# A change to a kernel

A Trainium2 kernel in raw Bass. Each change is traced through the code before it is run; then its result is given, and at the end why.

## The inputs

From the reference program:

~~~python
kernel_name = 'mk_gnn_resnorm_d4_gnn_r32_0ad430'
~~~

The reference program's inputs, by name, type and shape:

~~~text
x: float32 [3125, 128]
src: int32 [53125]
dst: int32 [53125]
edge_attr_20: float32 [53125, 20]
edge_attr_64: float32 [53125, 64]
edge_weight: float32 [53125]
L0_gnn_eps: float32 [4]
L0_gnn_W1: float32 [4, 32, 128]
L0_gnn_b1: float32 [4, 32]
L0_gnn_g1: float32 [4, 32]
L0_gnn_bt1: float32 [4, 32]
L0_gnn_W2: float32 [4, 32, 32]
L0_gnn_b2: float32 [4, 32]
L0_gnn_g2: float32 [4, 32]
L0_gnn_bt2: float32 [4, 32]
L0_gnn_W3: float32 [4, 128, 32]
L0_gnn_b3: float32 [4, 128]
L1_gnn_W1: float32 [128, 320]
L1_gnn_b1: float32 [128]
L1_gnn_W2: float32 [128, 128]
L1_gnn_b2: float32 [128]
L1_gnn_U1: float32 [128, 256]
L1_gnn_c1: float32 [128]
L1_gnn_U2: float32 [128, 128]
L1_gnn_c2: float32 [128]
L2_gnn_W1: float32 [3, 128, 256]
L2_gnn_W2: float32 [3, 256, 128]
L2_gnn_gamma: float32 [3, 256]
L2_gnn_beta: float32 [3, 256]
L2_gnn_t: float32 [3]
L3_gnn_W_in: float32 [128, 128]
L3_gnn_b_in: float32 [128]
L3_gnn_W_f: float32 [128, 20]
L3_gnn_b_f: float32 [128]
L3_gnn_W_out: float32 [128, 128]
L3_gnn_b_out: float32 [128]
~~~

## The kernel

This version passes the check below. Parts that the changes do not touch are left out, as marked.

~~~python
import numpy as np
import concourse.bass as bass
import concourse.mybir as mybir
from contextlib import ExitStack
F32, BF16, F16 = mybir.dt.float32, mybir.dt.bfloat16, mybir.dt.float16
I32, I16 = mybir.dt.int32, mybir.dt.int16
ALU = mybir.AluOpType
ACT = mybir.ActivationFunctionType
AX = mybir.AxisListType
N = 3125
E = 53125
D = 128
# ... lines 13 to 28 left out
PIECES = [(j, j * PW, min(PW, N - j * PW)) for j in range((N + PW - 1) // PW)]
# ... lines 30 to 32 left out
GL, GH = 4, 32
FE, FR = 64, 20
ROW = 24
ONE_C, RCUT_C, DST_C, SRC_C = 20, 21, 22, 23
AL, AH = 3, 256
# ... lines 38 to 43 left out
EW, PAIR = 128, 2
PAIRS = -(-E // (PAIR * EW))
TP = PAIRS // 2
MW = 64
MT = -(-N // MW)
VISITS = PAIRS + MT - 1
KB, RING, LAG = 3, 4, 2
EDGE_VISITS, SLOTS, DEPTH = PAIRS + NT - 1, 8, 4
assert PAIRS == 2 * TP and VISITS == 256 and EDGE_VISITS % 8 == 0 and N - (MT - 1) * MW < MW
RW = 6
class Steps:
    def __init__(self, eng, sem, base=0, apart=False):
        self.eng, self.sem, self.base, self.n, self.apart = eng, sem, base, 0, apart
# ... lines 57 to 63 left out
    def __init__(self, region, at=0, end=None):
        self.region, self.at, self.end = region, at, end or region.shape[1]
# ... lines 66 to 71 left out
def build(nc, a, out):
    ctx = ExitStack()
    with ctx, nc.allow_non_contiguous_dma(reason="small columns"):
        used, held = {}, []
        def sem(name):
            used[name] = used.get(name, 0) + 1
            held.append(nc.alloc_semaphore(f"{name}_{used[name]}"))
            return held[-1]
# ... lines 80 to 86 left out
        work = ctx.enter_context(nc.sbuf_tensor("work", [128, 4 * N], F32))
# ... lines 88 to 91 left out
        ps = ctx.enter_context(nc.psum_tensor("ps", [128, 8, 512], F32))
        T = [work[:, k * N:(k + 1) * N] for k in range(4)]
# ... lines 94 to 99 left out
        x_kept = nc.dram_tensor("x_kept", (D, N), F32, kind="Internal").ap()
# ... lines 101 to 122 left out
def prepare(G, keep):
    nc, a, sem, work, ranges, ident, ps = (G[k] for k in ("nc", "a", "sem", "work", "ranges", "ident", "ps"))
# ... lines 125 to 134 left out
    place, earlier, chosen, hot = ([o_(P, n, dt) for _ in range(2)] for n, dt in (
        (NC + 1, F32), (NC + 1, F32), (NC, F32), (NC, BF16)))
# ... lines 137 to 148 left out
    before, rest = w_(P, P, BF16), w_(P, P, BF16)
    ident16 = ident[:, :].bitcast(BF16).rearrange("p (c t) -> p c t", t=2)[0:CR, 0:CR, 1]
    s_rows, s_load, s_const, s_v = sem("rows_loaded"), sem("sources_loaded"), sem("constants_ready"), sem("vector_step")
# ... lines 152 to 158 left out
    with nc.Block() as block:
        @block.sync
        def _(eng):
            eng.dma_start(dst_i, a["dst"].rearrange("(r c) -> r c", r=CR)).then_inc(s_rows, 16)
            eng.dma_start(src_i, a["src"].rearrange("(r c) -> r c", r=CR)).then_inc(s_rows, 16)
# ... lines 164 to 168 left out
        def _(eng):
            imprecise = dict(allow_small_or_imprecise_dtypes=True)
            step = Steps(eng, s_p)
            for out, size in ((lo, 0), (up, 1)):
                eng.iota(out, pattern=[[WN, NW]], base=WN * size, channel_multiplier=0,
                         **imprecise).then_inc(s_const, 1)
            eng.iota(chunk_id, pattern=[[1, CJ]], base=1, channel_multiplier=CJ, **imprecise).then_inc(s_const, 1)
            eng.iota(bin_id, pattern=[[1, NB]], base=0, channel_multiplier=0, **imprecise).then_inc(s_const, 1)
            eng.iota(base_w, pattern=[[WBASE, NW]], base=0, channel_multiplier=0, **imprecise).then_inc(s_const, 1)
            eng.iota(win_id, pattern=[[1, NW + 1]], base=0, channel_multiplier=0, **imprecise).then_inc(s_const, 1)
            eng.memset(ident[:, :], 0.0)
            eng.memset(rest, 1.0).then_inc(s_const, 1)
            step(eng.memset(before, 1.0))
            eng.affine_select(out=ident[:, :], in_=ident[:, :], compare_op=ALU.not_equal, fill=1.0, base=0,
                              pattern=[[-1, 128]], channel_multiplier=1).then_inc(s_const, 1)
            eng.affine_select(out=before, in_=before, compare_op=ALU.is_gt, fill=0.0, base=0,
                              pattern=[[1, P]], channel_multiplier=-1)
            eng.affine_select(out=rest, in_=rest, compare_op=ALU.is_ge, fill=0.0, base=0,
                              pattern=[[-1, P]], channel_multiplier=1).then_inc(s_const, 1)
# ... lines 188 to 199 left out
        def _(eng):
            for b, h in MOVES:
                eng.wait_ge(s_moved, h + 1)
                eng.activation(low_v[:, h * HALF:(h + 1) * HALF], ps[0:P, b + 2, 0:HALF], ACT.Copy).then_inc(s_out, 1)
            eng.activation(low_c[:, 0:NC].rearrange("p (r j) -> p r j", j=CJ),
                           ps[0:P, 1, 0:NC].rearrange("p (j r) -> p r j", j=CJ), ACT.Copy).then_inc(s_out, 1)
            with eng.Fori(0, NB // 2) as i:
                for k in range(2):
                    eng.wait_ge(s_rank, i * 2 + k + 1)
                    eng.activation(earlier[k][:, 0:NC], ps[0:P, 2 * k, 0:NC], ACT.Copy).then_inc(s_early, 1)
        @block.tensor
        def _(eng):
            eng.wait_ge(s_const, 9)
# ... lines 213 to 220 left out
            for b, h in MOVES:
                for j in range(CJ):
                    at = (CJ - 1 - j) * NW + h * HALF
                    for part, bank in ((win16, b), (code16, b), (low16, b + 2)):
                        ins = eng.matmul(ps[0:P, bank, 0:HALF], part[:, j * P:(j + 1) * P], pick[:, at:at + HALF],
                                         start=j == 0 and part is not code16,
                                         stop=j == CJ - 1 and part is not win16, skip_group_check=True)
# ... lines 228 to 236 left out
        def _(eng):
# ... lines 238 to 241 left out
            eng.wait_ge(s_rows, 32)
# ... lines 243 to 247 left out
            eng.wait_ge(s_const, 9)
            step(eng.tensor_scalar(chunk_rev, chunk_id, -1.0, float(NC + 1), ALU.mult, ALU.add))
            h3, g3 = (x[:, 0:NKEY * CJ].rearrange("p (w j) -> p w j", j=CJ) for x in (hit, hit2))
            lo3, up3 = (x.unsqueeze(2).to_broadcast([CR, NKEY, CJ]) for x in (lo, up))
            mn3, mx3 = (cmm[:, k * CJ:(k + 1) * CJ].unsqueeze(1).to_broadcast([CR, NKEY, CJ]) for k in (0, 1))
            id3, rv3 = (x.unsqueeze(1).to_broadcast([CR, NKEY, CJ]) for x in (chunk_id, chunk_rev))
# ... lines 254 to 282 left out
            step(eng.tensor_tensor(g3, chunk_id.unsqueeze(2).to_broadcast([CR, CJ, NW]),
                                   reach.unsqueeze(1).to_broadcast([CR, CJ, NW]), ALU.is_gt))
            step(eng.tensor_reduce(of_win, g3, axis=AX.X, op=ALU.add))
            step(eng.tensor_tensor(gx, win_id.unsqueeze(1).to_broadcast([CR, CJ, NW + 1]),
                                   of_win.unsqueeze(2).to_broadcast([CR, CJ, NW + 1]), ALU.is_equal))
            step(eng.tensor_tensor(hx, gx, ahead.unsqueeze(1).to_broadcast([CR, CJ, NW + 1]), ALU.mult))
# ... lines 289 to 301 left out
            for b, h in MOVES:
                eng.tensor_tensor(key_v[:, h * HALF:(h + 1) * HALF].rearrange("p (v w) -> p v w", w=NW),
                                  ps[0:P, b, 0:HALF].rearrange("p (v w) -> p v w", w=NW),
                                  base_w.unsqueeze(1).to_broadcast([P, F // 2, NW]), ALU.subtract)
# ... lines 306 to 337 left out
def adjacency(G, keep):
    nc, sem, work, ps, adj_all, adj, places, over_d = (
        G[k] for k in ("nc", "sem", "work", "ps", "adj_all", "adj", "places", "over_d"))
# ... lines 341 to 348 left out
    s_const, s_code, s_used, s_kept = sem("constants_ready"), sem("hots_ready"), sem("hots_used"), sem("window_kept")
# ... lines 350 to 360 left out
    with nc.Block() as block:
# ... lines 362 to 367 left out
        def _(eng):
            imprecise = dict(allow_small_or_imprecise_dtypes=True)
            eng.iota(code, pattern=[[1, WCOLS]], base=0, channel_multiplier=0, **imprecise).then_inc(s_const, 1)
            eng.iota(base_w, pattern=[[WBASE, NW]], base=0, channel_multiplier=0, **imprecise).then_inc(s_const, 1)
            eng.memset(adj_all[:, NT * N:NT * N + WN - 5], 0.0).then_inc(s_const, 1)
            eng.iota(low_iota, pattern=[[1, P]], base=0, channel_multiplier=0, **imprecise).then_inc(s_const, 1)
        @block.vector
        def _(eng):
            eng.wait_ge(s_const, 4)
            def body(g, parity, n):
                for k in range(n):
                    eng.wait_ge(s_used, g * GV + k * F + F)
                    at = low3[:, :, bass.ds(g * WG + k, 1)]
                    eng.tensor_tensor(lows[k].rearrange("p (v c) -> p v c", c=P),
                                      low_iota.unsqueeze(1).to_broadcast([P, F, P]), at.to_broadcast([P, F, P]),
# ... lines 383 to 387 left out
            eng.wait_ge(s_kept, NW + 2 * WG)
# ... lines 389 to 406 left out
        def _(eng):
            for _ in range(2 * WG):
                eng.nop(nofuse=True).then_inc(s_kept, 1)
            def body(g, parity, n):
                for k in range(n):
# ... lines 412 to 415 left out
                    eng.activation(out, ps[0:P, parity * WG + k, 0:WCOLS].rearrange("p (s c) -> p s c", c=WN)[:, :, 0:cols],
                                   ACT.Copy).then_inc(s_kept, 1)
            groups(eng, body)
        @block.tensor
        def _(eng):
            for _ in range(GV):
                eng.nop(nofuse=True).then_inc(s_used, 1)
            def body(g, parity, n):
                for k in range(n):
                    eng.wait_ge(s_kept, g * WG + k + 1)
# ... lines 426 to 435 left out
def gin(G):
    nc, a, sem, small, ident, ps, adj, T = (G[k] for k in ("nc", "a", "sem", "small", "ident", "ps", "adj", "T"))
    s_ = Words(small)
    w1, w2, w3 = s_(D, GL * GH), s_(GH, GL * GH), s_(GH, GL * D)
# ... lines 440 to 450 left out
    X, S, zb, h = T[1], T[2], T[3][0:GH, :], T[2][0:GH, :]
# ... lines 452 to 460 left out
    with nc.Block() as block:
        @block.sync
        def _(eng):
            for dst, src in ((T[0], a["x"]), (w1, a["gin_w1"]), (w2, a["gin_w2"]), (w3, a["gin_w3"]),
                             (b3, a["gin_b3"]),
                             (eps, a["gin_eps"].rearrange("(o l) -> o l", o=1).to_broadcast([D, GL]))):
                eng.dma_start(dst, src).then_inc(s_load, 16)
            for i, name in enumerate(("b1", "g1", "bt1", "b2", "g2", "bt2")):
                eng.dma_start(vec[:, i * GL:(i + 1) * GL], a["gin_" + name]).then_inc(s_load, 16)
        @block.vector
        def _(eng):
# ... lines 472 to 484 left out
            with eng.Fori(0, GL) as l:
# ... lines 486 to 488 left out
                eng.tensor_copy(w1l, w1[:, bass.ds(l * GH, GH)])
                eng.tensor_scalar(w1e, w1[:, bass.ds(l * GH, GH)], eps[:, bass.ds(l, 1)], None, ALU.mult)
                eng.tensor_copy(w2l, w2[:, bass.ds(l * GH, GH)])
# ... lines 492 to 524 left out
        def _(eng):
            eng.wait_ge(s_load, 192)
            for j in ACT_P:
                _, c0, cw = PIECES[j]
                eng.activation(X[:, c0:c0 + cw], T[0][:, c0:c0 + cw], ACT.Copy).then_inc(s_xa, 1)
            with eng.Fori(0, GL) as l:
                for b, s0, s1 in halves:
                    eng.wait_ge(s_y, l * 2 + b + 1)
                    eng.activation(parts[:, s0:s1, 0:GH],
                                   ps[0:P, b, 0:(s1 - s0) * GH].rearrange("p (s c) -> p s c", c=GH),
                                   ACT.Copy).then_inc(s_hi, 1)
                for j in ACT_P:
                    _, c0, cw = PIECES[j]
                    eng.wait_ge(s_sum, l * NP + j + 1)
                    eng.activation(S[0:YW - 1, c0:c0 + cw], ps[0:YW - 1, j, 0:cw], ACT.Copy).then_inc(s_sa, 1)
# ... lines 540 to 555 left out
        def _(eng):
            eng.wait_ge(s_merge, 1)
            with eng.Fori(0, GL) as l:
# ... lines 559 to 567 left out
                def tile(s, start, last):
                    for j, c0, cw in PIECES:
# ... lines 570 to 574 left out
                        ins = eng.matmul(ps[0:YW - 1, j, 0:cw], w, m, start=start, stop=last, skip_group_check=True)
# ... lines 576 to 595 left out
def mlp_first(G):
    a, small = G["a"], G["small"]
    s_ = Words(small, PAIR * PAIRS)
    hot_all = s_(EW, 2 * PAIR * MW)
    s_(TP, VISITS)
    done = s_(1, PAIRS, I32)
# ... lines 602 to 604 left out
    loads = ((wa, a["mlp_w1a"]), (wb, a["mlp_w1b"]), (last, e3.rearrange("(p j) e -> p (j e)", j=2)),
             (done, e3.rearrange("g e -> e g")))
    return dict(hot_all=hot_all, done=done, last=last, wa=wa, wb=wb, loads=loads, at=s_.at)
def layernorm(G, save_degree=False, fetch=None, early=None):
    nc, sem, small, ident, ps, T, deg_row = (G[k] for k in ("nc", "sem", "small", "ident", "ps", "T", "deg_row"))
# ... lines 610 to 613 left out
    s_const, s_z, s_mean, s_d, s_sq = (sem(n) for n in ("constants_ready", "residual_added", "mean_ready",
                                                        "centred", "squared"))
    s_var, s_sd, s_inv, s_spread, s_deg = (sem(n) for n in ("variance_ready", "deviation_ready", "inverted",
# ... lines 617 to 619 left out
    with nc.Block() as block:
        @block.sync
        def _(eng):
            if early:
                for dst, src in early["loads"]:
                    eng.dma_start(dst, src).then_inc(s_early, 16)
                eng.wait_ge(s_early, 16 * len(early["loads"]))
            if save_degree:
                eng.dma_start(deg_row[:, :], T[2][3 * GH:3 * GH + 1, :]).then_inc(s_deg, 16)
                eng.wait_ge(s_deg, 16)
# ... lines 630 to 633 left out
        def _(eng):
            eng.memset(epsc, EPS_LN)
            eng.memset(ones, 1.0 / D).then_inc(s_const, 1)
            for j, c0, cw in PIECES:
                eng.tensor_tensor(z[:, c0:c0 + cw], T[0][:, c0:c0 + cw], z[:, c0:c0 + cw], ALU.add).then_inc(s_z, 1)
            if save_degree:
                eng.wait_ge(s_deg, 16)
# ... lines 641 to 645 left out
            for g, tiles in groups:
                c0, c1 = tiles[0] * P, (tiles[-1] + 1) * P
                eng.wait_ge(s_spread, g + 1)
                eng.tensor_tensor(T[0][:, c0:c1], d[:, c0:c1], ps[:, g, 0:c1 - c0], ALU.mult)
        @block.tensor
        def _(eng):
            eng.wait_ge(s_const, 1)
# ... lines 653 to 661 left out
            for g, tiles in groups:
                for i, s in enumerate(tiles):
                    ins = eng.matmul(ps[:, g, i * P:(i + 1) * P], inv[:, s:s + 1].to_broadcast([P, D]),
# ... lines 665 to 667 left out
        def _(eng):
# ... lines 669 to 673 left out
            eng.wait_ge(s_const, 1)
            eng.wait_ge(s_var, 1)
            eng.activation(inv, ps[0:P, 7, 0:NT], ACT.Sqrt, bias=epsc[0:P, :]).then_inc(s_sd, 1)
def edge_mlp(G, first):
    nc, a, sem, work, small, ident, ps, T, p_rows, deg_row, x_kept, pay = (
        G[k] for k in ("nc", "a", "sem", "work", "small", "ident", "ps", "T", "p_rows", "deg_row", "x_kept", "pay"))
    x = T[0]
    groups = [(g, range(4 * g, min(NT, 4 * g + 4))) for g in reversed(range((NT + 3) // 4))]
    quads = [(g, range(4 * g, min(MT, 4 * g + 4))) for g in reversed(range((MT + 3) // 4))]
    NGR, NQ = len(groups), len(quads)
# ... lines 684 to 688 left out
    node, iota = l_(MW, 1), l_(EW, MW)
    QW_AT, R_AT = 4 * N - MT * MW - MT * D, 4 * N - MT * MW
    assert l_.at <= QW_AT
    qw = work[:, QW_AT:R_AT]
    qw3 = qw.rearrange("p (w c) -> p w c", c=D)
    R = work[:, R_AT:4 * N]
    stage = {g: work[0:P, R_AT + 512 * g:R_AT + 512 * g + len(t) * D] for g, t in groups[1:]}
    stage[NGR - 1] = pay[0:P, 0:D]
    HELD = 8
    h_ = Words(work, QW_AT + 2 * D, QW_AT + HELD * D)
# ... lines 699 to 701 left out
    hot_all, done, last, wa, wb = (first[k] for k in ("hot_all", "done", "last", "wa", "wb"))
    hot = [hot_all[:, b * PAIR * MW:(b + 1) * PAIR * MW] for b in range(2)]
    b1 = hot_all[0:MW, 0:D]
    iota_v = Words(small, PAIR * PAIRS + 2 * PAIR * MW)(TP, VISITS)
    visit = iota_v[0:1, :].bitcast(I32)
    done_f = done.bitcast(F32)
# ... lines 708 to 712 left out
    SUM = [ps[:, 4 + b, 0:MW] for b in range(2)]
    PASSED = ps[0:EW, 3, 0:VISITS]
    s_b1, s_kept, s_src, s_dst = (sem(n) for n in ("bias_loaded", "x_kept", "sources_loaded", "targets_loaded"))
    s_const, s_place, s_qw, s_w1e, s_late = (sem(n) for n in (
        "constants_ready", "places_ready", "tile_cleared", "w1e_loaded", "late_w1e_loaded"))
    s_rows, s_p, s_prow, s_qrow, s_q = (sem(n) for n in (
        "p_product", "p_read_out", "p_rows_written", "q_product", "q_read_out"))
    s_t, s_pass, s_count, s_tab, s_f, s_clear = (sem(n) for n in (
        "table_step", "passed_ready", "passed_counted", "visits_ready", "targets_ready", "sums_cleared"))
    s_km = [sem(f"edges_loaded_{b}") for b in range(KB)]
    s_g = [sem(f"rows_gathered_{b}") for b in range(RING)]
    s_ht, s_prod, s_gd, s_add, s_relu, s_hot, s_tot, s_r = (sem(n) for n in (
        "hots_by_node", "preactivation", "groups_gathered", "rows_added", "relu_ready", "hots_by_edge", "pair_summed",
# ... lines 726 to 739 stand in the diff
        at = visit[0:1, max(v, 0):min(v + n, VISITS)]
        _, words = nc.values_load_multi_w_load_instructions(
            at, engines=[eng.engine], min_val=0, max_val=(MT - 1) * 512 + PAIR * (PAIRS - 1),
            skip_runtime_bounds_check_because="each word is made of a pair below PAIRS and a tile below the tile count")
        return dict(zip(range(max(v, 0), min(v + n, VISITS)), words))
    WITHIN = "both parts of a visit's word are bounded by the way the table is made"
    def column_of(word):
        return nc.s_assert_within(word & 511, 0, PAIR * (PAIRS - 1), skip_runtime_bounds_check_because=WITHIN)
    def slot_of(word, slots):
        return nc.s_assert_within(word & (PAIR * (slots - 1)), 0, PAIR * (slots - 1),
                                  skip_runtime_bounds_check_because=WITHIN)
    def tile_of(word):
        return nc.s_assert_within(word >> 9, 0, MT - 1, skip_runtime_bounds_check_because=WITHIN)
# ... lines 753 to 755 left out
        eng.dma_start(p_rows.rearrange("(s p) c -> p s c", p=P)[:, tiles[0]:tiles[-1] + 1, :],
                      stage[g].rearrange("p (s c) -> p s c", c=D)).then_inc(s_prow, 16)
    with nc.Block() as block:
        @block.sync
        def _(eng):
            eng.dma_start(src_i, a["src_all"]).then_inc(s_src, 16)
            for n in range(0, NGR, 2):
                rows_out(eng, n)
# ... lines 764 to 772 stand in the diff
                    words = visits_of(eng, v, 8)
                c, b = column_of(words[v]), v % KB
                if v >= KB:
                    eng.wait_ge(s_prod, v - KB + 1)
                eng.dma_start(kmat[b][0:MW, :].bitcast(I32),
                              a["dst_all"].rearrange("(o e) -> o e", o=1)[:, bass.ds(c * EW, PAIR * EW)]
                              .to_broadcast([MW, PAIR * EW])).then_inc(s_km[b], 16)
                eng.dma_start(kmat[b][MW:128, :],
                              a["edge_attr_64"][:, bass.ds(c * EW, PAIR * EW)]).then_inc(s_km[b], 16)
            eng.wait_ge(s_gd, PAIRS)
            for dst, src in ((w2, a["mlp_w2"]), (u1b, a["mlp_u1b"]), (u1a, a["mlp_u1a"])):
# ... lines 784 to 790 stand in the diff
            eng.wait_ge(s_prod, VISITS)
            eng.dma_start(deg, deg_row).then_inc(s_deg, 16)
            eng.wait_ge(s_r, VISITS)
            eng.dma_start(x, x_kept[:, :]).then_inc(s_back, 16)
        @block.gpsimd
        def _(eng):
            imprecise = dict(allow_small_or_imprecise_dtypes=True)
            eng.iota(group_id, pattern=[[1, 2]], base=0, channel_multiplier=2, **imprecise).then_inc(s_const, 1)
# ... lines 799 to 804 stand in the diff
            eng.iota(iota, pattern=[[1, MW]], base=0, channel_multiplier=0, **imprecise).then_inc(s_place, 1)
            eng.iota(tile_v, pattern=[[1, VISITS]], base=0, channel_multiplier=0, **imprecise).then_inc(s_place, 1)
            eng.wait_ge(s_src, 16)
            eng.wait_ge(s_tab, 1)
            eng.wait_ge(s_prow, 16 * NGR)
            for g in range(PAIRS + LAG):
                if g < PAIRS:
                    if g >= RING:
                        n = eng.value_load(done[0:1, g - RING:g - RING + 1], min_val=1, max_val=VISITS)
# ... lines 814 to 825 left out
        def _(eng):
            step = Steps(eng, s_t)
            def tiles_of(out):
                step(eng.tensor_scalar(out, out, 1.0 / MW, 0.5 / MW - 0.5, ALU.mult, ALU.add))
                step(eng.tensor_scalar(out, out, MAGIC, -MAGIC, ALU.add, ALU.add))
            eng.wait_ge(s_const, 3)
# ... lines 832 to 838 left out
            step(eng.tensor_copy(done_f, done))
            tiles_of(done_f)
            step(eng.scalar_tensor_tensor(done_f, iota_v[0:1, 0:PAIRS], 1.0, done_f, ALU.add, ALU.add))
            step(eng.tensor_copy(done, done_f))
            eng.wait_ge(s_count, 1)
# ... lines 844 to 846 left out
            eng.wait_ge(s_b1, 16)
            eng.wait_ge(s_qw, 1)
            for n, (g, tiles) in enumerate(quads):
                w0, n_w, tall = tiles[0], len(tiles), min(MW, N - tiles[0] * MW)
                eng.wait_ge(s_qrow, n + 1)
                if w0 == 0:
                    eng.wait_ge(s_kept, 16)
                eng.tensor_tensor(qw3[0:tall, w0:w0 + n_w, :],
                                  ps[0:tall, 4 + g % 4, 0:n_w * D].rearrange("p (s c) -> p s c", c=D),
                                  b1[0:tall, :].unsqueeze(1).to_broadcast([tall, n_w, D]), ALU.add).then_inc(s_q, 1)
            eng.wait_ge(s_dst, 16)
            eng.tensor_copy(dst_f, dst_f.bitcast(I32)).then_inc(s_f, 1)
            eng.wait_ge(s_prow, 16 * NGR)
            eng.memset(R, 0.0).then_inc(s_clear, 1)
# ... lines 861 to 864 left out
            step(eng.tensor_scalar(tile_v, tile_v, float(MW), None, ALU.mult))
            eng.nop(nofuse=True).then_inc(s_tab, 1)
            eng.wait_ge(s_clear, 1)
            def by_node(v):
                b = v % KB
                eng.wait_ge(s_km[b], 32 * (v // KB + 1))
                eng.tensor_scalar(kmat[b][0:MW, :], kmat[b][0:MW, :].bitcast(I32), node[:, 0:1], tile_v[0:MW, v:v + 1],
                                  ALU.subtract, ALU.is_equal).then_inc(s_ht, 1)
            def by_edge(v, word):
# ... lines 874 to 876 left out
                for k in range(PAIR):
                    ins = eng.tensor_scalar(hot[v % 2][:, k * MW:(k + 1) * MW], iota, tile_v[:, v:v + 1],
# ... lines 879 to 889 left out
            def collect(v, word):
# ... lines 891 to 893 left out
                r = R[:, bass.ds(tile_of(word) * MW, MW)]
# ... lines 895 to 898 left out
            for v in range(VISITS):
                if v % 8 == 6 and v + 2 < VISITS:
                    words = {k: words[k] for k in words if k >= v - 1}
                    words.update(visits_of(eng, v + 2, 8))
                if v + 1 < VISITS:
                    by_node(v + 1)
                add(v, words[v])
                if v:
                    collect(v - 1, words[v - 1])
                if v + 1 < VISITS:
# ... lines 909 to 933 stand in the diff
        @block.tensor
        def _(eng):
            for n, (g, tiles) in enumerate(groups):
                if n >= 4:
                    eng.wait_ge(s_p, n - 3)
                for i, s in enumerate(tiles):
                    ins = eng.matmul(ps[0:P, g % 4, i * D:(i + 1) * D], x[:, s * P:(s + 1) * P], wa, start=True, stop=True)
                ins.then_inc(s_rows, 1)
            for n, (g, tiles) in enumerate(quads):
                if n >= 4:
                    eng.wait_ge(s_q, n - 3)
                if n == 3:
                    eng.wait_ge(s_p, NGR)
                    eng.wait_ge(s_pass, 1)
                    for j in range(2):
                        tall = TP - j
                        ins = eng.matmul(PASSED, one16[0:tall, :], passed[0:tall, j * VISITS:(j + 1) * VISITS],
                                         start=j == 0, stop=j == 1)
                    ins.then_inc(s_count, 1)
                for i, w in enumerate(tiles):
                    tall = min(MW, N - w * MW)
                    ins = eng.matmul(ps[0:tall, 4 + g % 4, i * D:(i + 1) * D], x[:, w * MW:w * MW + tall], wb,
                                     start=True, stop=True)
# ... lines 957 to 963 stand in the diff
                b, w = v % KB, tile_of(word)
                eng.wait_ge(s_ht, v + 1)
                if v >= 2:
                    eng.wait_ge(s_add, v - 1)
                for k in range(PAIR):
                    ins = eng.matmul(PROD[v % 2][:, k * D:(k + 1) * D], kmat[b][:, k * EW:(k + 1) * EW],
                                     qw[:, bass.ds(w * D, D)], start=True, stop=True)
                ins.then_inc(s_prod, 1)
            def total(v):
# ... lines 973 to 976 left out
                for k in range(PAIR):
                    ins = eng.matmul(SUM[v % 2], rows[v % 2][:, k * D:(k + 1) * D], hot[v % 2][:, k * MW:(k + 1) * MW],
                                     start=k == 0, stop=k == PAIR - 1)
                ins.then_inc(s_tot, 1)
            words = visits_of(eng, 0, 8)
            products(0, words[0])
            for v in range(VISITS):
                if v % 8 == 7 and v + 1 < VISITS:
                    words = visits_of(eng, v + 1, 8)
                if v + 1 < VISITS:
# ... lines 987 to 1005 stand in the diff
def genconv(G):
    nc, a, sem, small, ranges, ident, ps, adj, T, x_kept = (
        G[k] for k in ("nc", "a", "sem", "small", "ranges", "ident", "ps", "adj", "T", "x_kept"))
    pay, places, edge_rows = G["pay"], G["places"], G["edge_rows"]
    acc, x, z, den = T
    h1 = [T[2], T[3]]
    w2 = T[0][:, 0:2 * D].rearrange("p (k c) -> p k c", k=2)
    s_ = Words(small)
# ... lines 1014 to 1016 left out
    w1 = s_(D, AH)
# ... lines 1018 to 1020 left out
    ext, lim, spread, top = s_(D, 2), s_(D, 2), s_(D, 1), s_(D, 1)
# ... lines 1022 to 1033 left out
    s_z, s_e, s_m, s_f = sem("exponents_ready"), sem("exp_ready"), sem("message_ready"), sem("weighted_ready")
# ... lines 1035 to 1043 left out
    s_x, s_xa, s_xv, s_fin, s_back = (sem(n) for n in ("x_product", "x_by_scalar", "x_by_vector", "weights_free",
# ... lines 1045 to 1057 left out
    with nc.Block() as block:
        @block.sync
        def _(eng):
            eng.dma_start(t_all, a["agg_t"].rearrange("(o l) -> o l", o=1).to_broadcast([D, AL])).then_inc(s_t, 16)
# ... lines 1062 to 1082 left out
            eng.dma_start(T[0], x_kept[:, :]).then_inc(s_back, 16)
            eng.wait_ge(s_back, 16)
        @block.gpsimd
        def _(eng):
# ... lines 1087 to 1092 left out
            with eng.Fori(0, AL) as l:
                eng.wait_ge(s_spread, l + 1)
                eng.nop(nofuse=True)
                eng.partition_all_reduce(top, spread, D, bass.bass_isa.ReduceOp.max).then_inc(s_top, 1)
# ... lines 1097 to 1108 left out
        def _(eng):
# ... lines 1110 to 1123 left out
            with eng.Fori(0, AL) as l:
# ... lines 1125 to 1134 left out
                step(eng.tensor_tensor(spread, lim[:, 0:1], lim[:, 1:2], ALU.subtract))
                step(eng.tensor_scalar(spread, spread, BAND - REACH, 1.0 / BAND, ALU.add, ALU.mult))
                eng.tensor_scalar(spread, spread, 0.0, float(1 << 19), ALU.max, ALU.min).then_inc(s_spread, 1)
# ... lines 1138 to 1149 left out
                with eng.Fori(0, count) as b:
# ... lines 1151 to 1153 left out
                    def exponents(c0, c1):
                        zc = z[:, c0:c1]
                        zs(eng.tensor_scalar(zc, x[:, c0:c1], 0.0, t_l, ALU.max, ALU.mult))
                        eng.tensor_scalar(zc, zc, shift_z, 0.0, ALU.add, ALU.min).then_inc(s_z, 1)
                    exponents(0, 2 * P)
                    def message(s, k):
                        n, nf = r * (2 * NT) + NT + s, r * NT + s
                        eng.wait_ge(s_f, nf + 1)
                        eng.tensor_scalar(m, tile_cols(x, s), 0.0, EPS_MSG, ALU.max, ALU.add).then_inc(s_m, 1)
                        eng.wait_ge(s_m, nf + 1)
# ... lines 1164 to 1238 left out
        def _(eng):
            with eng.Fori(0, AL) as l:
                eng.wait_ge(s_fin, l + 1)
                eng.dma_start(w1, a["agg_w1"][:, bass.ds(l * AH, AH)]).then_inc(s_w1, 16)
# ... lines 1243 to 1246 left out
                with eng.Fori(0, count) as b:
# ... lines 1248 to 1253 left out
                    def high(q, s, k, first):
# ... lines 1255 to 1260 left out
                        eng.activation(parts[k][:, 0:D], MISC, ACT.Copy).then_inc(s_hi, 1)
                    for q in range(2):
# ... lines 1263 to 1269 left out
                        if q == 0:
                            for j in ACT_P:
                                _, c0, cw = PIECES[j]
                                eng.wait_ge(s_sum, r * (2 * NP) + j + 2)
                                eng.activation(den[:, c0:c0 + cw], ps[:, j, 0:cw], ACT.Copy).then_inc(s_dena, 1)
                eng.wait_ge(s_h, (l + 1) * NP)
                eng.dma_start(w2, a["agg_w2"][:, bass.ds(l * 2, 2), :]).then_inc(s_w2, 16)
                for k in range(2):
                    for j, c0, cw in PIECES:
                        eng.wait_ge(s_h1, l * (2 * NP) + k * NP + j + 1)
                        eng.activation(h1[k][:, c0:c0 + cw], ps[:, j, 0:cw], ACT.Copy).then_inc(s_h1o, 1)
# ... lines 1281 to 1293 left out
        def _(eng):
# ... lines 1295 to 1297 left out
            with eng.Fori(0, AL) as l:
# ... lines 1299 to 1304 left out
                with eng.Fori(0, count) as b:
                    r = before + b
                    for q in range(2):
# ... lines 1308 to 1312 left out
                        def products(s, k, first, last):
                            n = r * (2 * NT) + q * NT + s
                            eng.wait_ge(s_parts, n + 2)
                            for i in range(3):
                                for j, c0, cw in PIECES:
# ... lines 1318 to 1328 left out
                                    ins = eng.matmul(ps[:, j, 0:cw], parts[k][:, i * D:(i + 1) * D], cols,
                                                     start=first and i == 0, stop=last and i == 2,
                                                     skip_group_check=True)
# ... lines 1332 to 1341 left out
                for k in range(2):
                    for j, c0, cw in PIECES:
# ... lines 1344 to 1349 left out
                        eng.matmul(ps[:, j, 0:cw], w1[:, k * D:(k + 1) * D], x[:, c0:c0 + cw],
                                   start=True, stop=True).then_inc(s_h1, 1)
                eng.wait_ge(s_w2, l * 16 + 16)
                for j, c0, cw in PIECES:
                    eng.wait_ge(s_r1, l * (2 * NP) + 2 * j + 2)
                    eng.matmul(ps[:, j, 0:cw], w2[:, 0, :], h1[0][:, c0:c0 + cw], start=True, stop=False)
                    eng.matmul(ps[:, j, 0:cw], w2[:, 1, :], h1[1][:, c0:c0 + cw], start=False,
# ... lines 1357 to 1360 left out
def interaction_store(G):
    free = Words(G["adj_words"])
    rows_t = free(EW, PAIR * PAIRS * ROW)
    last, done = free(TP, 2, I32), free(1, PAIRS, I32)
    w_in, b_in, w_out, b_out = free(D, D), free(EW, D), free(D, D), free(D, 1)
    return dict(free=free, rows_t=rows_t, last=last, done=done, w_in=w_in, b_in=b_in, w_out=w_out, b_out=b_out)
def fetch_rows(G, store, eng, queue, signal):
    a, edge_rows = G["a"], G["edge_rows"]
    er = edge_rows.rearrange("(p c) f -> p (c f)", p=EW)
    half = PAIR * PAIRS * ROW // 2
    if queue == 0:
        ends = edge_rows.rearrange("(p g k) f -> p g k f", g=PAIRS, k=PAIR)[EW - 1, :, PAIR - 1, SRC_C:SRC_C + 1].bitcast(I32)
        eng.dma_start(store["w_in"], a["int_w_in"]).then_inc(signal, 16)
        eng.dma_start(store["b_in"], a["int_b_in"].rearrange("(o c) -> o c", o=1).to_broadcast([EW, D])).then_inc(signal, 16)
        eng.dma_start(store["last"], ends.rearrange("(p j) o -> p (j o)", j=2)).then_inc(signal, 16)
        eng.dma_start(store["done"], ends.rearrange("g o -> o g")).then_inc(signal, 16)
        eng.dma_start(store["w_out"], a["int_w_out"]).then_inc(signal, 16)
        eng.dma_start(store["b_out"], a["int_b_out"].rearrange("(c o) -> c o", o=1)).then_inc(signal, 16)
    at = queue * half
    eng.dma_start(store["rows_t"][:, at:at + half], er[:, at:at + half]).then_inc(signal, 16)
def interaction(G, store):
    nc, a, sem, work, small, ident, ps, T = (
        G[k] for k in ("nc", "a", "sem", "work", "small", "ident", "ps", "T"))
    h_rows = G["h_rows"]
    x, S = T[0], T[2]
    free, rows_t, last, done, w_in, b_in, w_out, b_out = (store[k] for k in (
        "free", "rows_t", "last", "done", "w_in", "b_in", "w_out", "b_out"))
    row3 = rows_t.rearrange("p (c f) -> p c f", f=ROW)
    row3_i = rows_t.bitcast(I32).rearrange("p (c f) -> p c f", f=ROW)
    last_f, done_f = last.bitcast(F32), done.bitcast(F32)
    groups = [(g, range(4 * g, min(NT, 4 * g + 4))) for g in range((NT + 3) // 4)]
    NGR = len(groups)
# ... lines 1393 to 1401 left out
    half = s_(D, 1)
# ... lines 1403 to 1406 left out
    s_const, s_wz, s_load, s_half = sem("constants_ready"), sem("weights_zeroed"), sem("weights_loaded"), sem("half_ready")
    s_rows, s_h, s_hrow = sem("rows_ready"), sem("h_read_out"), sem("h_rows_written")
    s_t, s_pass, s_count, s_tab, s_clear, s_one = (sem(n) for n in (
# ... lines 1410 to 1417 left out
        at = visit[0:1, max(v, 0):min(v + n, EDGE_VISITS)]
# ... lines 1419 to 1430 left out
    with nc.Block() as block:
        @block.sync
        def _(eng):
# ... lines 1434 to 1438 left out
            eng.wait_ge(s_hrow, 16 * NGR)
# ... lines 1440 to 1449 left out
        def _(eng):
            imprecise = dict(allow_small_or_imprecise_dtypes=True)
            eng.iota(group_id, pattern=[[1, 2]], base=0, channel_multiplier=2, **imprecise).then_inc(s_const, 1)
            eng.iota(iota_v, pattern=[[1, EDGE_VISITS]], base=0, channel_multiplier=0, **imprecise).then_inc(s_const, 1)
            eng.memset(one16, 1.0).then_inc(s_const, 1)
            eng.memset(w_f, 0.0).then_inc(s_wz, 1)
            eng.iota(tile_v, pattern=[[1, EDGE_VISITS]], base=0, channel_multiplier=0, **imprecise).then_inc(s_const, 1)
            eng.iota(iota, pattern=[[1, P]], base=0, channel_multiplier=0, **imprecise).then_inc(s_const, 1)
            eng.memset(S, 0.0).then_inc(s_clear, 1)
            eng.wait_ge(s_tab, 1)
            eng.wait_ge(s_hrow, 16 * NGR)
            for g in range(PAIRS + LAG):
                if g < PAIRS:
                    if g >= SLOTS:
                        n = eng.value_load(done[0:1, g - SLOTS:g - SLOTS + 1], min_val=1, max_val=EDGE_VISITS)
# ... lines 1465 to 1476 left out
        def _(eng):
# ... lines 1478 to 1481 left out
            eng.memset(half, 0.5).then_inc(s_half, 1)
            for g, tiles in groups:
                n = len(tiles)
                eng.wait_ge(s_rows, g + 1)
                eng.tensor_tensor(stage[g][:, 0:n * D].rearrange("p (s c) -> p s c", c=D),
                                  ps[0:P, g % 4, 0:n * D].rearrange("p (s c) -> p s c", c=D),
                                  b_in[0:P, :].unsqueeze(1).to_broadcast([P, n, D]), ALU.add).then_inc(s_h, 1)
            eng.wait_ge(s_const, 5)
# ... lines 1490 to 1496 left out
            step(eng.tensor_copy(done_f, done))
            tiles_of(done_f)
            step(eng.scalar_tensor_tensor(done_f, iota_v[0:1, 0:PAIRS], 1.0, done_f, ALU.add, ALU.add))
            step(eng.tensor_copy(done, done_f))
            eng.wait_ge(s_count, 1)
# ... lines 1502 to 1539 left out
            for v in range(EDGE_VISITS):
                if v % 8 == 0:
                    words = {k: words[k] for k in words if k >= v - 2}
                    words.update(visits_of(eng, v, 8))
# ... lines 1544 to 1550 left out
        def _(eng):
# ... lines 1552 to 1564 left out
            def attributes(v):
# ... lines 1566 to 1568 left out
                eng.activation(attr_t[v % DEPTH], TR[v % 2], ACT.Copy).then_inc(s_at, 1)
            def logs(v):
# ... lines 1571 to 1578 left out
                eng.activation(soft[b], soft[b], ACT.Ln, bias=half[0:EW, :], scale=0.5).then_inc(s_ln, 1)
# ... lines 1580 to 1588 left out
        def _(eng):
            for g, tiles in groups:
# ... lines 1591 to 1595 left out
                ins.then_inc(s_rows, 1)
# ... lines 1597 to 1601 left out
            ins.then_inc(s_count, 1)
            eng.wait_ge(s_h, NGR)
# ... lines 1604 to 1636 left out
    s_o, s_e, s_m, s_l, s_b = (sem(n) for n in ("output_product", "exp_ready", "product_bounded", "log_ready",
                                                "bias_ready"))
    b_low, e = s_(D, 1), T[1]
    with nc.Block() as block:
# ... lines 1641 to 1645 left out
        def _(eng):
            for j, c0, cw in PIECES:
                eng.wait_ge(s_m, j + 1)
                eng.activation(e[:, c0:c0 + cw], e[:, c0:c0 + cw], ACT.Exp).then_inc(s_e, 1)
            for j, c0, cw in PIECES:
                eng.wait_ge(s_e, j + 1)
                eng.activation(e[:, c0:c0 + cw], e[:, c0:c0 + cw], ACT.Ln, bias=half, scale=0.5).then_inc(s_l, 1)
        @block.vector
        def _(eng):
            eng.tensor_scalar(b_low, b_out, -LOG2, None, ALU.add).then_inc(s_b, 1)
            for j, c0, cw in PIECES:
                eng.wait_ge(s_o, j + 1)
                eng.tensor_scalar(e[:, c0:c0 + cw], ps[:, j, 0:cw], b_out, A_MAX, ALU.add, ALU.min).then_inc(s_m, 1)
# ... lines 1659 to 1664 left out
    nc, sem, T, out = G["nc"], G["sem"], G["T"], G["out"]
# ... lines 1666 to 1671 left out
def layout(inputs):
# ... lines 1673 to 1676 left out
    src_all = np.concatenate([i["src"], np.zeros(over, np.int32)]).astype(np.int32)
    dst_all = np.concatenate([i["dst"], np.full(over, N, np.int32)]).astype(np.int32)
    bits = lambda v: v.astype(np.int32, copy=False).view(np.float32)[:, None]
    w = i["edge_weight"][:, None]
    pay = np.concatenate([i["edge_attr_20"], np.zeros_like(w), w, bits(i["dst"]), bits(i["src"])], axis=1)
    r = dict(x=i["x"].T, src=i["src"], dst=i["dst"], src_cols=cols(i["src"]), dst_cols=cols(i["dst"]),
             src_all=src_all.reshape(-1, EW).T, dst_cols_all=dst_all.reshape(-1, EW).T, dst_all=dst_all,
             edge_pay=pay, edge_attr_64=spare(i["edge_attr_64"].T),
             gin_w1=i["L0_gnn_W1"].transpose(2, 0, 1).reshape(D, GL * GH),
             gin_w2=i["L0_gnn_W2"].transpose(2, 0, 1).reshape(GH, GL * GH),
             gin_w3=i["L0_gnn_W3"].transpose(2, 0, 1).reshape(GH, GL * D),
             gin_b3=i["L0_gnn_b3"].T, gin_eps=i["L0_gnn_eps"])
    for n in ("b1", "g1", "bt1", "b2", "g2", "bt2"):
# ... lines 1690 to 1696 stand in the diff
             agg_w2=i["L2_gnn_W2"].reshape(AL * 2, D, D).transpose(1, 0, 2),
             agg_vec=gb.transpose(3, 0, 1, 2).reshape(D, AL * 4), agg_t=i["L2_gnn_t"])
    r.update(int_w_in=i["L3_gnn_W_in"].T, int_b_in=i["L3_gnn_b_in"], int_w_f=i["L3_gnn_W_f"].T,
             int_b_f=i["L3_gnn_b_f"], int_w_out=i["L3_gnn_W_out"].T, int_b_out=i["L3_gnn_b_out"])
    return {k: np.ascontiguousarray(v) for k, v in r.items()}
def kernel(**inputs):
    import concourse.bacc as bacc
    from concourse.bass_utils import run_bass_kernel_spmd as run
    nc = bacc.Bacc("TRN2", target_bir_lowering=False, num_devices=1)
# ... lines 1706 to 1712 left out
~~~

## The check

Each version is built for the chip and then run in the instruction-level simulator with its race detector on. The run must end, and the outputs must be finite and agree with the reference within bounds. A version can fail by a data race, a semaphore race, a deadlock, NaN or inf, wrong values, a read of memory that it has not written, or a refusal by the build. The simulator fills memory that was never written with NaN and refuses most reads of bytes that still belong to an earlier tile.

## Change 1, to the kernel above

~~~diff
--- before.py
+++ after.py
@@ -726,14 +726,16 @@
         "tile_added"))
     n_ = Words(small)
     w2, u1a, u1b = (n_(D, D) for _ in range(3))
+    w2u = w2
     n_ = Words(small, EW * 5 + 32, EW * 5 + 32 + VISITS)
-    u2, c1, c2 = n_(D, D), n_(D, 1), n_(D, 1)
-    b2 = done.bitcast(F32)[0:1, 0:D]
+    u2, c1, c2, b2 = n_(D, D), n_(D, 1), n_(D, 1), n_(D, 1)
+    b2u = done.bitcast(F32)[0:1, 0:D]
+    FOLD, FOLD_B = ps[:, 7, 0:D], ps[0:1, 7, D:2 * D]
     assert PAIR * PAIRS + 2 * PAIR * MW == EW * 5 + 32 and PAIRS >= D
-    deg, agg, update = T[1][0:1, :], T[1], T[1]
-    s_late_w, s_late_u, s_deg, s_back, s_m, s_mo = (sem(n) for n in (
-        "message_weights_loaded", "update_weights_loaded", "degree_loaded", "x_back", "messages_ready",
-        "messages_read_out"))
+    deg, update = T[1][0:1, :], T[1]
+    s_late_w, s_late_u, s_deg, s_back, s_fold, s_folded = (sem(n) for n in (
+        "message_weights_loaded", "update_weights_loaded", "degree_loaded", "x_back", "weights_joined",
+        "joined_read_out"))
     s_u, s_uo, s_o = sem("hidden_ready"), sem("hidden_read_out"), sem("update_ready")
     READ = VISITS - 4
     def visits_of(eng, v, n):
@@ -764,9 +766,6 @@
             eng.wait_ge(s_qrow, NQ)
             eng.wait_ge(s_kept, 16)
             eng.dma_start(dst_f.bitcast(I32), a["dst_cols_all"]).then_inc(s_dst, 16)
-            eng.wait_ge(s_count, 1)
-            eng.dma_start(qw3[FE:128, 0:HELD, :],
-                          a["mlp_w1e"].unsqueeze(1).to_broadcast([FE, HELD, D])).then_inc(s_late, 16)
             eng.wait_ge(s_tab, 1)
             for v in range(VISITS):
                 if v % 8 == 0:
@@ -784,7 +783,7 @@
                 eng.dma_start(dst, src).then_inc(s_late_w, 16)
             eng.wait_ge(s_r, READ)
             eng.wait_ge(s_tot, READ)
-            for dst, src in ((u2, a["mlp_u2"]), (b2, a["mlp_b2"].rearrange("(o c) -> o c", o=1)),
+            for dst, src in ((u2, a["mlp_u2"]), (b2, a["mlp_b2"].rearrange("(c o) -> c o", o=1)),
                              (c1, a["mlp_c1"].rearrange("(c o) -> c o", o=1)),
                              (c2, a["mlp_c2"].rearrange("(c o) -> c o", o=1))):
                 eng.dma_start(dst, src).then_inc(s_late_u, 16)
@@ -799,6 +798,24 @@
             eng.iota(iota_v, pattern=[[1, VISITS]], base=0, channel_multiplier=0, **imprecise).then_inc(s_const, 1)
             eng.memset(one16, 1.0).then_inc(s_const, 1)
             eng.memset(qw3[0:MW, MT - 1, :], 0.0).then_inc(s_qw, 1)
+            def spread(w0, w1):
+                eng.tensor_copy(qw3[FE:128, w0:w1, :],
+                                qw3[FE:128, HELD:HELD + 1, :].to_broadcast([FE, w1 - w0, D])).then_inc(s_late, 1)
+            half = (HELD + 1 + MT) // 2
+            eng.wait_ge(s_const, 3)
+            eng.wait_ge(s_qw, 1)
+            eng.wait_ge(s_w1e, 16)
+            spread(HELD + 1, half)
+            eng.wait_ge(s_rows, NGR)
+            eng.dma_start(b1, a["mlp_b1"].rearrange("(o c) -> o c", o=1).to_broadcast([MW, D])).then_inc(s_b1, 16)
+            eng.wait_ge(s_late, 1)
+            spread(half, MT)
+            eng.wait_ge(s_count, 1)
+            eng.wait_ge(s_late, 2)
+            eng.wait_ge(s_qrow, NQ)
+            eng.wait_ge(s_kept, 16)
+            spread(0, HELD)
+            eng.wait_ge(s_late, 3)
             eng.wait_ge(s_qrow, NQ)
             eng.wait_ge(s_kept, 16)
             eng.iota(node, pattern=[[0, 1]], base=0, channel_multiplier=1, **imprecise).then_inc(s_place, 1)
@@ -909,25 +926,23 @@
                     by_edge(v + 1, words[v + 1])
             collect(VISITS - 1, words[VISITS - 1])
             for j, c0, cw in PIECES:
-                eng.wait_ge(s_m, j + 1)
-                eng.tensor_copy(agg[:, c0:c0 + cw], ps[:, j, 0:cw]).then_inc(s_mo, 1)
-            for j, c0, cw in PIECES:
                 eng.wait_ge(s_o, j + 1)
                 eng.tensor_scalar(update[:, c0:c0 + cw], ps[:, j, 0:cw], c2, None, ALU.add)
         @block.scalar
         def _(eng):
+            eng.dma_start(qw3[FE:128, HELD, :], a["mlp_w1e"]).then_inc(s_w1e, 16)
             for n, (g, tiles) in enumerate(groups):
                 eng.wait_ge(s_rows, n + 1)
                 eng.activation(stage[g], ps[0:P, g % 4, 0:len(tiles) * D], ACT.Copy).then_inc(s_p, 1)
                 if n % 2 == 1:
                     rows_out(eng, n)
-            eng.dma_start(b1, a["mlp_b1"].rearrange("(o c) -> o c", o=1).to_broadcast([MW, D])).then_inc(s_b1, 16)
             eng.dma_start(x_kept[:, :], x).then_inc(s_kept, 16)
-            eng.dma_start(qw3[FE:128, HELD:MT, :],
-                          a["mlp_w1e"].unsqueeze(1).to_broadcast([FE, MT - HELD, D])).then_inc(s_w1e, 16)
             for v in range(VISITS):
                 eng.wait_ge(s_add, v + 1)
                 eng.activation(rows[v % 2], rows[v % 2], ACT.Relu).then_inc(s_relu, 1)
+            eng.wait_ge(s_fold, 2)
+            eng.activation(w2u, FOLD, ACT.Copy).then_inc(s_folded, 1)
+            eng.activation(b2u, FOLD_B, ACT.Copy).then_inc(s_folded, 1)
             for j, c0, cw in PIECES:
                 eng.wait_ge(s_u, j + 1)
                 eng.activation(R[:, c0:c0 + cw], ps[:, j, 0:cw], ACT.Relu, bias=c1).then_inc(s_uo, 1)
@@ -957,7 +972,7 @@
                 ins.then_inc(s_qrow, 1)
             eng.wait_ge(s_q, NQ)
             eng.wait_ge(s_w1e, 16)
-            eng.wait_ge(s_late, 16)
+            eng.wait_ge(s_late, 3)
             eng.wait_ge(s_tab, 1)
             eng.nop(nofuse=True)
             def products(v, word):
@@ -987,19 +1002,20 @@
                     products(v + 1, words[v + 1])
                 total(v)
             eng.wait_ge(s_late_w, 48)
+            eng.wait_ge(s_late_u, 64)
+            eng.matmul(FOLD, w2, u1b, start=True, stop=True).then_inc(s_fold, 1)
+            eng.matmul(FOLD_B, b2, u1b, start=True, stop=True).then_inc(s_fold, 1)
             eng.wait_ge(s_r, VISITS)
+            eng.wait_ge(s_folded, 2)
             for j, c0, cw in PIECES:
-                eng.matmul(ps[:, j, 0:cw], w2, R[:, c0:c0 + cw], start=True, stop=False, skip_group_check=True)
-            eng.wait_ge(s_late_u, 64)
+                eng.matmul(ps[:, j, 0:cw], w2u, R[:, c0:c0 + cw], start=True, stop=False, skip_group_check=True)
             eng.wait_ge(s_deg, 16)
             for j, c0, cw in PIECES:
-                eng.matmul(ps[:, j, 0:cw], b2, deg[:, c0:c0 + cw], start=False, stop=True,
-                           skip_group_check=True).then_inc(s_m, 1)
+                eng.matmul(ps[:, j, 0:cw], b2u, deg[:, c0:c0 + cw], start=False, stop=False, skip_group_check=True)
             eng.wait_ge(s_back, 16)
             for j, c0, cw in PIECES:
-                eng.wait_ge(s_mo, j + 1)
-                eng.matmul(ps[:, j, 0:cw], u1b, agg[:, c0:c0 + cw], start=True, stop=False)
-                eng.matmul(ps[:, j, 0:cw], u1a, x[:, c0:c0 + cw], start=False, stop=True).then_inc(s_u, 1)
+                eng.matmul(ps[:, j, 0:cw], u1a, x[:, c0:c0 + cw], start=False, stop=True,
+                           skip_group_check=True).then_inc(s_u, 1)
             for j, c0, cw in PIECES:
                 eng.wait_ge(s_uo, j + 1)
                 eng.matmul(ps[:, j, 0:cw], u2, R[:, c0:c0 + cw], start=True, stop=True).then_inc(s_o, 1)
@@ -1690,7 +1706,7 @@
         r["gin_" + n] = i["L0_gnn_" + n].T
     w1, u1 = i["L1_gnn_W1"].T, i["L1_gnn_U1"].T
     r.update(mlp_w1a=w1[:D], mlp_w1b=w1[D:2 * D], mlp_w1e=w1[2 * D:], mlp_b1=i["L1_gnn_b1"],
-             mlp_w2=i["L1_gnn_W2"].T, mlp_b2=i["L1_gnn_b2"], mlp_u1a=u1[:D], mlp_u1b=u1[D:],
+             mlp_w2=i["L1_gnn_W2"], mlp_b2=i["L1_gnn_b2"], mlp_u1a=u1[:D], mlp_u1b=u1[D:],
              mlp_c1=i["L1_gnn_c1"], mlp_u2=i["L1_gnn_U2"].T, mlp_c2=i["L1_gnn_c2"])
     gb = np.stack([i["L2_gnn_gamma"].reshape(AL, 2, D), i["L2_gnn_beta"].reshape(AL, 2, D)], axis=1)
     r.update(agg_w1=i["L2_gnn_W1"].transpose(1, 0, 2).reshape(D, AL * AH),
~~~

### Trace

1. Hunks in order.
   - Names: `w2u = w2`. `b2` becomes a `[D,1]` column after `c2`. `b2u` is row 0 of `done`. `FOLD` and `FOLD_B` sit in PSUM bank 7, columns 0:128 and 128:256. `s_fold`, `s_folded` replace `s_m`, `s_mo`, and `agg` goes.
   - Sync: the late `mlp_w1e` broadcast DMA and its `s_count` wait go; `b2` loads as a column.
   - GpSimd: three `spread` copies over `qw3[64:128]`, the `b1` DMA, and extra waits.
   - Vector: the `agg` read-out goes.
   - Scalar: `mlp_w1e` goes to window 8 only, first on the queue; the `b1` and wide DMAs go; two PSUM copies are added.
   - Tensor: `s_late` target 3; two fold matmuls; one three-part accumulation per bank.
   - Layout: `mlp_w2` is no longer transposed.

2. Constants. 53125/256 rounds up to PAIRS = 208, so TP = 104, MT = 49 and VISITS = 256, as asserted. `QW_AT` = 12500 − 3136 − 6272 = 3092 and `R_AT` = 9364. T[1] is columns 3125..6250 and x is 0..3125, so window 0 overlaps the last 33 columns of x.

3. Is `b2` within its region? It starts at word 672 and ends at 928; `u2` takes 128, then `c1`, `c2`, `b2` one each, 131 words in all. These lie over `iota_v`/`visit` words 0..130. The DMA follows `s_r` ≥ 252 and `s_tot` ≥ 252. Visit words are loaded eight at a time, so by then Vector and Tensor have passed words 0..130, and Sync loads them in its own earlier loop. No word in columns 0..130 remains live. No overlap.

4. Is the early scalar DMA safe? It writes `qw3[64:128, 8, :]`, columns 4116..4244. The `h_` scratch ends at `QW_AT + HELD * D` = 4116, exclusive, and x ends at 3125. The stages lie from 9364 up, or in `pay`. It is inside T[1]. What the previous block left running is not fully printed; its printed `s_early` and `s_deg` DMAs are waited for inside it.

5. First two spreads. HELD + 1 = 9 and `half` = 58 // 2 = 29. After `s_w1e` ≥ 16 the source row has landed, since all 16 increments are needed. The first copy writes windows 9..28, then 29..48, both on partitions 64..127. Vector's sums write `qw3[0:tall]` with tall ≤ 64 and the memset of window 48 uses `0:MW`, so partitions are disjoint. Source and destination start at partition 64, both in SBUF, and each Q7 core reads its own partitions, so the Trainium skill's warning about consecutive Pool instructions is not met.

6. Does `spread(0, HELD)` tread on live bytes? It writes columns 3092..4116, partitions 64..127: the tail of x and the `h_` scratch.
   - x is read by Tensor's quads, closed by `s_qrow` ≥ NQ, and by the save DMA, closed by `s_kept` ≥ 16.
   - `passed` and `one16` are read by the PASSED matmuls, closed by `s_count` ≥ 1.
   - These are the same three conditions the removed Sync DMA had collected. Vector's steps after `s_pass` that are printed, up to its `s_count` wait, touch `done` and `iota_v`, in `small`; lines 844 to 846 are left out.

7. Does the removed `s_count` wait on Sync protect something else? Sync next waits `s_tab`, which Vector signals after its own `s_count` wait, so the order survives.

8. `b1` moves to GpSimd behind `s_rows` ≥ NGR. It lands in `hot_all[0:64, 0:128]`. Scalar's loop used to stand behind all NGR row products before issuing it; the new wait states that directly. If `wa` lies there (lines 602 to 604 are left out), all its reads are over. Vector still waits `s_b1` ≥ 16.

9. Can the new GpSimd waits close a cycle? NT = 25 gives NGR = 7.
   - `s_w1e` needs only Scalar's first instruction. `s_rows` 7 needs Tensor and Scalar's read-outs, neither needing later GpSimd work.
   - `s_count` needs `s_p` 7 and `s_pass`; Vector reaches the latter after `s_const` ≥ 3, already signalled.
   - Quads from n = 4 need `s_q`, hence `s_b1`, which GpSimd issued before waiting on `s_count`. So `s_qrow` completes.
   - `s_place` comes later on GpSimd, but it stood behind `s_qrow` already, and `s_count` precedes `s_qrow` on Tensor.
   The chain ends.

10. Are all windows covered before `products`? Partitions 64..127: window 8 by `s_w1e`, 9..28, 29..48 and 0..7 by `s_late` ≥ 3, one increment each. Partitions 0..63 by `s_q` ≥ NQ. All 49 windows are complete at `products(0)`.

11. Fold algebra. The earlier result was `u1b.T (W2 R + b2 deg)`. As stationary operand the joined weight must be `W2.T u1b`. With `w2` loaded as W2, `matmul(FOLD, w2, u1b)` gives exactly that, and `FOLD_B` gives `b2.T u1b`, shape [1,128]. The layout hunk removes the transpose to match, so the values agree.

12. Bank 7 occupants. Both folds use `start=True` in one bank; per the Trainium skill the second clears bits, not data, and neither accumulates later, so FOLD survives. Was another engine reading bank 7? Quads used 4..7, read under `s_q`. PROD's bank is left out, but Tensor's totals consume rows after add and relu, the last before the folds; their wait lines 973 to 976 are left out. Scalar reads only at `s_fold` ≥ 2. Tensor then holds at `s_folded` ≥ 2. Bank indices of `PIECES` rest on hidden `PW`; layernorm reads variance from bank 7 apart from its pieces.

13. In-place `w2u` over `w2`: `s_fold` = 2 means both matmuls have completed, so the old weight is no longer read. `b2u` overwrites `done`; GpSimd's value loads of it precede the last gathers, and `s_gd` ≥ PAIRS stands before `s_late_w` on Sync, which Tensor awaits. Ordered.

14. Could the earlier `s_late_u` wait hang? Sync needs only READ = 252 of `s_r` and `s_tot`; Tensor has issued all 256 totals. It resolves.

15. Accumulation, banks j: `w2u` with start, `b2u` without, `u1a` with stop, once per bank, with different banks between. `s_r` ≥ VISITS frees SUM banks 4 and 5. Scalar overwrites R after `s_u` j+1; matmuls complete in program order, so all `w2u` reads of R are over. Vector writes `update` over T[1] after `s_o`, behind every `deg` read. Bank j is rewritten by `u2` only after `s_uo` j+1. With `agg` gone, `s_m`/`s_mo` protected nothing else printed.

16. Weighing. No fault was found on printed lines. The riskiest new access is `spread(0, HELD)` over the x tail and scratch, closed by `eng.wait_ge(s_count, 1)` with `s_qrow` NQ and `s_kept`. The next is `w2u` over `w2`, closed by `eng.wait_ge(s_fold, 2)`. The forecast is that the version passes.

Verdict before the run: it passes the check (chance of passing: 86 in 100).

### Result

The version passed the check. It also gave the right result on a Trainium2 chip.

## Why change 1 passed

A near version failed with a data race:

~~~text
RaceCondition: Serialization hazard (Pool instruction with Q7 core 4 writing SBUF partitions 64-79 then Pool instruction with Q7 core 0 writing SBUF partitions 64-79): the earlier instruction is Pool instruction #67 and engine Pool is only synchronized with Pool instructions through #64 when the current instruction issues; two Q7 cores both reading, or both writing, the same 16 SBUF partitions at the same time can corrupt data and hang the Pool engine (seen on trn2 hardware). Make the Pool engine wait for the earlier instruction's completion before it issues the current one.
Earlier instruction:
[cut]
~~~

From that version to this one:

~~~diff
--- before.py
+++ after.py
@@ -803,11 +803,18 @@
                                 qw3[FE:128, HELD:HELD + 1, :].to_broadcast([FE, w1 - w0, D])).then_inc(s_late, 1)
             half = (HELD + 1 + MT) // 2
+            eng.wait_ge(s_const, 3)
+            eng.wait_ge(s_qw, 1)
             eng.wait_ge(s_w1e, 16)
             spread(HELD + 1, half)
             eng.wait_ge(s_rows, NGR)
             eng.dma_start(b1, a["mlp_b1"].rearrange("(o c) -> o c", o=1).to_broadcast([MW, D])).then_inc(s_b1, 16)
+            eng.wait_ge(s_late, 1)
             spread(half, MT)
             eng.wait_ge(s_count, 1)
+            eng.wait_ge(s_late, 2)
+            eng.wait_ge(s_qrow, NQ)
+            eng.wait_ge(s_kept, 16)
             spread(0, HELD)
+            eng.wait_ge(s_late, 3)
             eng.wait_ge(s_qrow, NQ)
             eng.wait_ge(s_kept, 16)
~~~

The weakest place is `spread(HELD + 1, half)`. Its operands start at partition 64, so Q7 core 0 serves 64–79. Pool instructions just ahead start lower: `iota_v` has TP = 104 rows, and the `PASSED` matmul reads `one16[0:tall, :]` with tall up to 104. With a start at partition 0, core 4 serves 64–79.

The rule is the message's: two cores must not both read, or both write, the same 16 partitions at once, and Pool issue order does not prevent it. The GPSIMD page supports the ordering half: consecutive Pool instructions are no barrier between cores, and a semaphore wait is needed.

The near version lacked `eng.wait_ge(s_const, 3)`, and its message reports core 4 (#67) then core 0 writing 64–79, with Pool synchronized only through #64. The pair is not named; #67 is likely the `one16` memset, followed by the first spread. Here the `s_const` wait needs all three constants complete. `eng.wait_ge(s_qw, 1)` covers a memset on partitions 0–63.

The reverse hazard stands at the end: `iota`, EW = 128 rows, follows `spread(0, HELD)`. `eng.wait_ge(s_late, 3)` separates them. No run with only that wait removed is shown.

The trace in hindsight. The forecast was right, but the trace dismissed the core hazard for a wrong reason. Step 5 is false: "each Q7 core reads its own partitions, so the Trainium skill's warning about consecutive Pool instructions is not met". That compares the spreads with each other only. Core 0 serves 64–79 in a spread and core 4 does in the start-0 constants; the waits on `s_const` 3 and `s_late` 3 close it. Step 9 used `s_const` ≥ 3 only against deadlock. Step 16 leaves the core overlap out of its risks, and that is what the near version's message reports. The access it ranks first was a fair concern: the near version also lacked the `s_qrow` and `s_kept` waits before `spread(0, HELD)`, though its message does not report that.

Steps 4, 6, 8 and 12 rested partly on left-out lines; the pass settles those doubts for the simulator. Steps 10 and 11 hold.

To carry over. When a Pool compute instruction starting at partition 64 is added beside Pool instructions starting at partition 0, map each operand's partitions to Q7 cores from its own start. Find the completion wait before and after it.
